# A change to a kernel

A Trainium2 kernel in raw Bass. Each change is traced through the code before it is run; then its result is given, and at the end why.

## The inputs

From the reference program:

~~~python
kernel_name = 'mk_xattn_ffn_d2_seqx_r4_788ec7'
~~~

The reference program's inputs, by name, type and shape:

~~~text
x: float32 [32, 128, 512]
ctx_2048: float32 [32, 128, 512]
L0_xattn_w: float32 [512]
L0_xattn_u: float32 [512]
L0_ffn_Wa: float32 [512, 1536]
L0_ffn_Wp: float32 [512, 512]
L0_ffn_w_std: float32 [16]
L0_ffn_w_rec: float32 [16]
L1_xattn_Wi: float32 [1536, 16]
L1_xattn_bi: float32 [16]
L1_xattn_Wf: float32 [1536, 16]
L1_xattn_bf: float32 [16]
L1_xattn_ln_scale: float32 [512]
L1_ffn_gate_w: float32 [512, 32]
L1_ffn_w_gate: float32 [32, 512, 192]
L1_ffn_w_up: float32 [32, 512, 192]
L1_ffn_w_down: float32 [32, 192, 512]
~~~

## The kernel

This version passes the check below. Parts that the changes do not touch are left out, as marked.

~~~python
from contextlib import ExitStack
import concourse.bass as bass
from concourse import mybir
F32 = mybir.dt.float32
BF16 = mybir.dt.bfloat16
F16 = mybir.dt.float16
U32 = mybir.dt.uint32
ALU = mybir.AluOpType
ACT = mybir.ActivationFunctionType
AX = mybir.AxisListType
P = 128
NEG = -1.0e30
K_SHIFT = 16.0
ROUND = 1.5 * 2.0 ** 23
U_CAP = 70.0
def build(nc, x, ctx_in, w, u, Wa, Wp, w_std, w_rec, Wi, bi, Wf, bf, ln_scale, gate_w, w_gate, w_up,
          w_down, out, NB=None, NE=None):
    B, T, D = x.shape
    H = w_std.shape[0]
    R = 8
    DH = D // H
    DS = DH - R
    KC = D // P
    E = gate_w.shape[1]
    INTER = w_gate.shape[2]
    I2 = INTER - P
    CAP = 2 * (B * T * 8 // E)
    assert T == P and H == 16 and DH == 32 and KC == 4 and E == 32 and INTER == 192
    nb, ne = NB or B, NE or E
    THRESH = 0.1
    QSCALE = float(DH) ** -0.5
    TOK = B * T
    GROUP = 2 * P
    SLOTS = E * CAP
    COLS = SLOTS // P
    WSC = 256.0
    acc_d = nc.dram_tensor("acc_scratch", [TOK + GROUP, D], F32, kind="Internal").ap()
    z_d = nc.dram_tensor("z_scratch", [TOK + GROUP, D], F32, kind="Internal").ap()
    slot_d = nc.dram_tensor("slot_scratch", [SLOTS + P, 2], U32, kind="Internal").ap()
    with ExitStack() as whole:
        def sem(name):
            return whole.enter_context(nc.semaphore(name))
        def sbw(name, shape, dt=F32):
            return whole.enter_context(nc.sbuf_tensor(name, shape, dt))
        ps = whole.enter_context(nc.psum_tensor("ps", [P, 8, 512], F32))
        counts = sbw("counts", [P, E], U32)
        with ExitStack() as ctx:
            def sb(name, shape, dt=F32):
                return ctx.enter_context(nc.sbuf_tensor(name, shape, dt))
# ... lines 50 to 113 left out
            on = sb("on", [P, D])
# ... lines 115 to 176 left out
            zero = sb("zero", [P, 2 * D])
# ... lines 178 to 184 left out
            act_step = sem("act_step")
            dve_step = sem("dve_step")
            pool_step = sem("pool_step")
# ... lines 188 to 259 left out
            scratch_set = sem("scratch_set")
# ... lines 261 to 279 left out
            def _(sp):
# ... lines 281 to 288 left out
                for k in range(KC):
                    for j, (c0, l0) in enumerate([(0, v_end), (q_end, ql_end)]):
                        sp.dma_start(wqk[:, k, j, :, 0:DS],
                                     wa_v[:, k, c0:c0 + H * DS].rearrange("p (h d) -> p h d", h=H)).then_inc(wa_loaded, 16)
                        sp.dma_start(wraw[:, (2 * k + j) * H * R:(2 * k + j + 1) * H * R],
                                     wa_v[:, k, l0:l0 + H * R]).then_inc(wa_loaded, 16)
                sp.dma_start(wv[:, :, :], wa_v[:, :, k_end:v_end]).then_inc(wa_loaded, 16)
                sp.dma_start(wp[:, :, :], Wp.rearrange("(k p) n -> p k n", p=P)).then_inc(wa_loaded, 16)
                sp.wait_ge(zeros_ready, 1)
                sp.sem_inc(zeros_ready, -1)
                for t_ in (acc_d, z_d):
                    sp.dma_start(t_[TOK:TOK + GROUP, :].rearrange("(p a) d -> p (a d)", p=P), zero[:, :])\
                      .then_inc(scratch_set, 16)
                sp.dma_start(slot_d[0:SLOTS, :].rearrange("(p s) c -> p (s c)", p=P), blank)\
                  .then_inc(scratch_set, 16)
                sp.wait_ge(masks_ready, 1)
                sp.sem_inc(masks_ready, -1)
                for a, (W_, c0) in enumerate([(Wi, 0), (Wf, 32)]):
                    v_ = W_.rearrange("(j k p) n -> p j k n", j=3, p=P)
                    for k in range(KC):
                        sp.dma_start(wg[:, 0, k, c0:c0 + H], v_[:, 0, k, :]).then_inc(wg_loaded, 16)
                        sp.dma_start(wg[:, 1, k, c0:c0 + H], v_[:, 1, k, :]).then_inc(wg_loaded, 16)
                        sp.dma_start(cm[:, a, 0, k * H:(k + 1) * H], v_[:, 2, k, :]).then_inc(wg_loaded, 16)
                sp.dma_start(gbias[0:H, :], bi.rearrange("(h a) -> h a", a=1)).then_inc(wg_loaded, 16)
                sp.dma_start(gbias[32:32 + H, :], bf.rearrange("(h a) -> h a", a=1)).then_inc(wg_loaded, 16)
                sp.dma_start(lnsc[:, :], ln_scale.partition_broadcast(P)).then_inc(wg_loaded, 16)
                sp.dma_start(gw[:, :, :], gate_w.rearrange("(k p) e -> p k e", p=P)).then_inc(wg_loaded, 16)
                def load_x(i):
                    sp.wait_ge(x_free, 1)
                    sp.sem_inc(x_free, -1)
                    sp.dma_start(xt[:, :], x[bass.ds(i, 1)].rearrange("a p d -> p (a d)")).then_inc(x_loaded, 16)
                def load_ctx(i):
                    sp.wait_ge(ct_free, 1)
                    sp.sem_inc(ct_free, -1)
                    sp.dma_start(ct[:, :], ctx_in[bass.ds(i, 1)].rearrange("a p d -> p (a d)")).then_inc(ctx_loaded, 16)
                def store(i):
                    sp.wait_ge(x3_go, 1)
                    sp.sem_inc(x3_go, -1)
                    sp.dma_start(acc_d[bass.ds(i * P, P), :], x3[:, :]).then_inc(x3_stored, 16)
                load_x(1)
                load_ctx(1)
# ... lines 330 to 343 left out
            def _(pool):
# ... lines 345 to 369 left out
                pool.affine_select(out=ind[:, :, :], in_=ind[:, :, :], compare_op=ALU.not_equal, fill=1.0, base=0,
                                   pattern=[[-1, 4], [-4, 4]], channel_multiplier=1).then_inc(pool_step, 1)
                pool.wait_ge(pool_step, 1)
                pool.sem_inc(pool_step, -1)
                pool.affine_select(out=bd[32:32 + H, :, :, :], in_=bd[32:32 + H, :, :, :],
                                   compare_op=ALU.not_equal, fill=1.0, base=0,
                                   pattern=[[-1, 4], [-4, 4], [0, T]], channel_multiplier=1).then_inc(pool_step, 1)
                pool.wait_ge(pool_step, 1)
                pool.sem_inc(pool_step, -1)
# ... lines 379 to 392 left out
                pool.iota(blank.bitcast(mybir.dt.int32).rearrange("p (a s c) -> p a s c", s=2, c=2)[:, :, :, 0],
                          pattern=[[0, COLS // 2], [P, 2]], base=TOK, channel_multiplier=1).then_inc(pool_step, 1)
                pool.wait_ge(pool_step, 1)
                pool.sem_inc(pool_step, -1)
# ... lines 397 to 407 left out
                def hold_ctx():
                    pool.wait_ge(ctx_used, 1)
                    pool.sem_inc(ctx_used, -1)
                    pool.tensor_copy(vTk[:, :, :], vT[:, :, :])
                    pool.tensor_copy(ctk[:, :], ct[:, :]).then_inc(pool_step, 1)
                    pool.wait_ge(pool_step, 1)
                    pool.sem_inc(pool_step, -1)
                    pool.sem_inc(ct_free, 1)
# ... lines 416 to 429 left out
                def second_residual():
# ... lines 431 to 436 left out
                    pool.sem_inc(x3_stored, -16)
                    pool.tensor_tensor(x3[:, :], x2[:, :], hw[:, :], ALU.add).then_inc(x3_ready, 1)
                def store_pairs():
                    pool.wait_ge(pairs_ready, 1)
                    pool.sem_inc(pairs_ready, -1)
                    for k in range(8):
                        pool.indirect_dma_start(out=slot_d[:, :], out_offset=bass.IndirectOffsetOnAxis(ap=slots[:, k:k + 1], axis=0),
                                                in_=pair[:, k, :], in_offset=None).then_inc(pairs_stored, 16)
                pool.wait_ge(tabs_ready, 1)
                pool.sem_inc(tabs_ready, -1)
                def pairs_done(n):
                    pool.wait_ge(pairs_stored, n * (16 * 8))
                    pool.sem_inc(pairs_free, 1)
                pool.wait_ge(scratch_set, 48)
                pool.sem_inc(scratch_set, -48)
                def step(ab, cd, pairs, ahead):
                    if ab:
                        hold_ctx()
                    if cd:
                        minus_running_max()
                    if ahead:
                        weigh_keys()
                    if pairs is not None:
                        store_pairs()
                    if ab:
                        spread_ctx()
                    if cd:
                        second_residual()
                    if pairs is not None:
                        pairs_done(pairs)
# ... lines 467 to 478 left out
            def _(act):
# ... lines 480 to 490 left out
                act.sem_inc(tab_parts, -1)
                act.activation(srl[:, 0:2, :], hs_[:, 0:2, :], ACT.Ln).then_inc(act_step, 1)
                act.wait_ge(act_step, 1)
                act.sem_inc(act_step, -1)
                act.activation(srl[:, 2:4, :], srl[:, 0:2, :], ACT.Exp, scale=0.5).then_inc(srs_ready, 1)
                def rstd_of(n, eps):
                    act.wait_ge((st0, st1, st2, st3)[n], 1)
                    act.sem_inc((st0, st1, st2, st3)[n], -1)
                    act.activation(lnv[n][:, :], mv[n][:, 1:2], ACT.Ln, bias=eps[:, :]).then_inc(act_step, 1)
                    act.wait_ge(act_step, 1)
                    act.sem_inc(act_step, -1)
                    act.activation(rstd[n][:, :], lnv[n][:, :], ACT.Exp, scale=-0.5).then_inc((rs0, rs1, rs2, rs3)[n], 1)
                def exp_k():
                    act.wait_ge(kT_ps, 1)
# ... lines 505 to 507 left out
                def vT_copy():
                    act.wait_ge(cT_ps, 1)
                    act.sem_inc(cT_ps, -1)
                    act.activation(vT[:, :, :].rearrange("p k t -> p (k t)"), ps[:, 0, :], ACT.Copy).then_inc(vT_ready, 1)
                def xnT_copy():
                    act.wait_ge(xnT_ps, 1)
                    act.sem_inc(xnT_ps, -1)
                    act.activation(xnT[:, :, :].rearrange("p k t -> p (k t)"), ps[:, 3, :], ACT.Copy).then_inc(xnT_ready, 1)
                def k_copy():
                    act.wait_ge(k_ps, 1)
                    act.sem_inc(k_ps, -1)
                    act.activation(ks[:, :, :].rearrange("p k t -> p (k t)"), ps[:, 1, :], ACT.Copy).then_inc(k_ready, 1)
                def v_copy():
                    act.wait_ge(v_ps, 1)
                    act.sem_inc(v_ps, -1)
                    act.activation(vs[:, :], ps[:, 2, :], ACT.Copy).then_inc(v_ready, 1)
                def exps(r):
                    act.wait_ge(nm_ready, 1)
# ... lines 526 to 537 left out
                def oT_copy():
                    act.wait_ge(oT_ps, 1)
                    act.sem_inc(oT_ps, -1)
                    act.activation(oT[:, :, :].rearrange("p k t -> p (k t)"), ps[:, 0, :], ACT.Copy).then_inc(oT_ready, 1)
                def qT_copy():
                    act.wait_ge(qT_ps, 1)
                    act.sem_inc(qT_ps, -1)
                    act.activation(qT[:, :, :].rearrange("p k t -> p (k t)"), ps[:, 4, :], ACT.Copy).then_inc(qT_ready, 1)
# ... lines 546 to 593 left out
                def step(ab, cd, before, ahead):
                    if cd:
                        rstd_of(2, eps5)
                        qT_copy()
                    if ab:
                        x1_copy()
                    if cd:
                        log_gates()
                    if ahead:
                        rstd_of(0, eps5)
                    if ab:
                        k_copy()
                    if ahead:
                        exp_k()
                        vT_copy()
                    if cd:
                        efm_part()
                        exp_log_d((0, 1))
                    if ab:
                        v_copy()
                    if cd:
                        exp_log_d((2, 3))
                    if ab:
                        exps(0)
                        exps(1)
                        exps(2)
                    if cd:
                        squares()
                    if ab:
                        pT_copy(1)
                    if cd:
                        head_rstd()
                    if ab:
                        exps(3)
                        pT_copy(3)
                    if ahead:
                        rstd_of(1, eps5)
                    if cd:
                        rstd_of(3, eps5)
                    if ahead:
                        xnT_copy()
                    if cd:
                        zT_copy(before)
                    if ab:
                        oT_copy()
                    if cd:
                        router_exp()
# ... lines 641 to 855 left out
            def _(dve):
# ... lines 857 to 907 left out
                def flat(t):
                    return t[:, :, :].rearrange("p k t -> p (k t)")
# ... lines 910 to 913 left out
                def key_norm():
                    norm(0, xt[:, :], kn[:, :], kn_ready)
# ... lines 916 to 1057 left out
                def wide(t, n):
                    return t[:, :].unsqueeze(2).to_broadcast([P, H, n])
# ... lines 1060 to 1176 left out
                def step(ab, cd, pairs, ahead):
                    if cd:
                        stats(2, x2[:, :])
                    if pairs:
                        take_places()
                    if cd:
                        norm(2, x2[:, :], qn[:, :], qn_ready)
                    if ab:
                        q_copy()
                    if ahead:
                        key_stats()
                    if pairs:
                        make_pairs()
                    if ahead:
                        key_norm()
                    if cd:
                        gate_sums()
                        decayed_scores((0, 1))
                    if ahead:
                        wkv_terms()
                        wkv_scans()
                    if cd:
                        decayed_scores((2, 3))
                    if ab:
                        row_max(0)
                        row_max(1)
                    if ahead:
                        wkv_ratio()
                    if cd:
                        normalize_heads()
                    if ab:
                        row_max(2)
                    if cd:
                        head_mean()
                    if ab:
                        pT_copy(0)
                        row_max(3)
                    if cd:
                        head_var()
                        head_norm()
                    if ab:
                        pT_copy(2)
                    if ahead:
                        first_residual()
                    if cd:
                        third_stats()
                    if ahead:
                        norm(1, x1n[:, :], xn[:, :], xn_ready)
                    if cd:
                        third_norm()
                    if ab:
                        divide_by_row_sums()
                    if cd:
                        router_max()
                        choose()
                    if ab:
                        add_attention()
                    if ahead:
                        dve.sem_inc(x1_go, 1)
# ... lines 1236 to 1251 left out
                dve.sem_inc(cnt_ps, -1)
                dve.tensor_scalar(cntf[:, :], ps[:, 7, 0:E], float(CAP), 1.0, ALU.min, ALU.max).then_inc(dve_step, 1)
                dve.wait_ge(dve_step, 1)
                dve.sem_inc(dve_step, -1)
# ... lines 1256 to 1261 left out
                dve.sem_inc(pairs_free, -1)
        with ExitStack() as ctx:
            def sb(name, shape, dt=F32):
                return ctx.enter_context(nc.sbuf_tensor(name, shape, dt))
            NGRP = CAP // GROUP
            USUAL = NGRP // 2 + 1
            ident = sb("ident2", [P, P])
            zero_i = sb("zero_i", [P, P])
            wst = sb("wst", [P, KC, 2 * INTER])
            wdst = sb("wdst", [P, 2, D])
            wh = sb("wh", [P, 2, KC, 2 * INTER], F16)
            wl = sb("wl", [P, 2, KC, 2 * INTER], F16)
            dh = sb("dh", [P, 2, 2, D], F16)
            dl = sb("dl", [P, 2, 2, D], F16)
            slot_t = sb("slot_t", [P, COLS, 2], U32)
            rare_rows = sb("rare_rows", [P, 2], U32)
            rows_now = sb("rows_now", [P, 2], U32)
            wts_now = sb("wts_now", [P, 2])
            m_add = sb("m_add", [P, 2], U32)
            xg = [sb(f"xg{b}", [P, 2, D]) for b in range(USUAL)]
            xh = sb("xh", [P, KC, GROUP], F16)
            xl = sb("xl", [P, KC, GROUP], F16)
            s1 = sb("s1", [P, GROUP])
            s2 = sb("s2", [I2, GROUP])
            h1 = sb("h1", [P, GROUP])
            h2 = sb("h2", [I2, GROUP])
            hh1 = sb("hh1", [P, GROUP], F16)
            hx2 = sb("hx2", [P, GROUP], F16)
            hl1 = sb("hl1", [P, GROUP], F16)
            y = sb("y", [P, 2, D])
            w_loaded = sem("w_loaded")
            w_staged = sem("w_staged")
            hi_ready = sem("hi_ready")
            hi_down_ready = sem("hi_down_ready")
            slots_loaded = sem("slots_loaded")
            wh_ready0 = sem("wh_ready0")
# ... lines 1298 to 1310 left out
            s_ready = sem("s_ready")
            hx2_ready = sem("hx2_ready")
            hh1_ready = sem("hh1_ready")
            hl1_ready = sem("hl1_ready")
            y_ps = sem("y_ps")
            wy_ready = [sem(f"wy_ready{h}") for h in range(2)]
            added = [sem(f"added{h}") for h in range(2)]
            copied = sem("copied")
            id_ready = sem("id_ready")
            slots_ready = sem("slots_ready")
            all_added = sem("all_added")
            wh_ready = (wh_ready0, wh_ready1)
            block2 = ctx.enter_context(nc.Block())
            def pairs_of_experts(eng, expert):
                with eng.Fori(0, ne // 2 - 1) as i:
                    for j in range(2):
                        expert(2 * i + j, j, True)
                for j in range(2):
                    expert(ne - 2 + j, j, j == 0)
            def count_of(eng, e):
                return eng.value_load(counts[0:1, bass.ds(e, 1)], min_val=1, max_val=CAP)
            def rolled_groups(eng, n, group):
                with eng.Fori(2, USUAL) as g:
                    with eng.If(n > g * GROUP):
                        group(g)
                with eng.If(n > USUAL * GROUP):
                    with eng.Fori(USUAL, NGRP) as g:
                        with eng.If(n > g * GROUP):
                            group(g)
            def written_out_groups(eng, n, group):
                for g in range(2, USUAL):
                    with eng.If(n > g * GROUP):
                        group(g, g)
                with eng.If(n > USUAL * GROUP):
                    with eng.Fori(USUAL, NGRP) as g:
                        with eng.If(n > g * GROUP):
                            group(g, 1)
            @block2.sync
            def _(sp):
                def load(e):
                    for src, c1_, c2_ in ((w_gate, 0, 2 * P), (w_up, P, 2 * P + I2)):
                        v_ = src[bass.ds(e, 1)].rearrange("a (k p) n -> p (a k) n", p=P)
                        sp.dma_start(wst[:, :, c1_:c1_ + P], v_[:, :, 0:P]).then_inc(w_loaded, 16)
                        sp.dma_start(wst[:, :, c2_:c2_ + I2], v_[:, :, P:INTER]).then_inc(w_loaded, 16)
                    v_ = w_down[bass.ds(e, 1)].rearrange("a i d -> (a i) d")
                    sp.dma_start(wdst[:, 0, :], v_[0:P, :]).then_inc(w_loaded, 16)
                    sp.dma_start(wdst[0:I2, 1, :], v_[P:INTER, :]).then_inc(w_loaded, 16)
                sp.dma_start(slot_t[:, :, :], slot_d[0:SLOTS, :].rearrange("(p s) c -> p s c", p=P)).then_inc(slots_loaded, 16)
                load(0)
                with sp.Fori(1, ne) as e:
                    sp.wait_ge(w_staged, 1)
                    sp.sem_inc(w_staged, -1)
                    load(e)
                sp.wait_ge(w_staged, 1)
                sp.sem_inc(w_staged, -1)
                sp.wait_ge(all_added, 1)
                sp.sem_inc(all_added, -1)
                sp.dma_start(out.rearrange("b t d -> (b t) d"), acc_d[0:TOK, :]).then_inc(copied, 16)
                sp.wait_ge(copied, 16)
            @block2.gpsimd
            def _(pool):
                def gather(b, rows):
                    pool.wait_ge(rows_free[b], 1)
                    pool.sem_inc(rows_free[b], -1)
                    for h in range(2):
                        pool.indirect_dma_start(out=xg[b][:, h, :], out_offset=None, in_=z_d[:, :],
                                                in_offset=bass.IndirectOffsetOnAxis(ap=rows(h), axis=0)).then_inc(landed[b], 16)
                def add_rows():
                    for h in range(2):
                        pool.wait_ge(wy_ready[h], 1)
                        pool.sem_inc(wy_ready[h], -1)
                        pool.indirect_dma_start(out=acc_d[:, :], out_offset=bass.IndirectOffsetOnAxis(ap=m_add[:, h:h + 1], axis=0),
                                                in_=y[:, h, :], in_offset=None, compute_op=ALU.add).then_inc(added[h], 16)
                def group(col, b):
                    gather(b, lambda h: slot_t[:, col + h, 0:1])
                    add_rows()
                def rare_group(col):
                    pool.tensor_copy(rare_rows[:, :], slot_t[:, bass.ds(col, 2), 0]).then_inc(pool_step, 1)
                    pool.wait_ge(pool_step, 1)
                    pool.sem_inc(pool_step, -1)
                    gather(1, lambda h: rare_rows[:, h:h + 1])
                    add_rows()
                def expert(e):
                    c0 = e * (CAP // P)
                    group(c0, 0)
                    group(c0 + 2, 1)
                    n = pool.value_load(counts[0:1, e:e + 1], min_val=1, max_val=CAP)
                    for g in range(2, USUAL):
                        with pool.If(n > g * GROUP):
                            group(c0 + 2 * g, g)
                    with pool.If(n > USUAL * GROUP):
                        with pool.Fori(USUAL, NGRP) as g:
                            with pool.If(n > g * GROUP):
                                rare_group(c0 + g * 2)
                pool.memset(zero_i[:, :], 0.0)
                for t_ in (hh1, hx2, hl1):
                    pool.memset(t_[:, :], 0.0)
                pool.memset(dh[:, 1, :, :], 0.0)
                pool.memset(dl[:, 1, :, :], 0.0)
                pool.memset(y[:, :, :], 0.0)
                pool.memset(wts_now[:, :], 0.0)
                for t_ in (m_add, rows_now):
                    pool.iota(t_[:, :].bitcast(mybir.dt.int32), pattern=[[P, 2]], base=TOK, channel_multiplier=1).then_inc(pool_step, 1)
                    pool.wait_ge(pool_step, 1)
                    pool.sem_inc(pool_step, -1)
                pool.affine_select(out=ident[:, :], in_=zero_i[:, :], compare_op=ALU.not_equal, fill=1.0, base=0,
                                   pattern=[[-1, P]], channel_multiplier=1).then_inc(pool_step, 1)
                pool.wait_ge(pool_step, 1)
                pool.sem_inc(pool_step, -1)
                pool.sem_inc(id_ready, 2)
                for b in range(USUAL):
                    pool.sem_inc(rows_free[b], 1)
                for h in range(2):
                    pool.sem_inc(wy_ready[h], 1)
                pool.wait_ge(slots_loaded, 16)
                pool.sem_inc(slots_loaded, -16)
                pool.sem_inc(slots_ready, 1)
                for e in range(ne):
                    expert(e)
                add_rows()
                add_rows()
            @block2.tensor
            def _(pe):
                n_landed = [pe.alloc_register(f"n_landed{b}") for b in range(USUAL)]
                for b in range(USUAL):
                    pe.reg_mov(n_landed[b], 0)
                def turn(b):
                    pe.reg_add(n_landed[b], n_landed[b], 32)
                    pe.wait_ge(landed[b], pe.snap(n_landed[b], min_val=32, max_val=32 * E * NGRP))
                    for bank, signal in ((0, rows_ps_act), (1, rows_ps_dve)):
                        for n in range(2):
# ... lines 1442 to 1446 left out
                def down(j, b=None):
                    pe.wait_ge(hx2_ready, 2)
                    pe.sem_inc(hx2_ready, -2)
                    for h in range(2):
                        o, t = ps[:, 5 + h, :], slice(h * P, h * P + P)
                        m = pe.matmul(o, hx2[:, t], dh[:, j, 1, :], start=True, stop=False)
                        if h == 0 and b is not None:
                            m.then_inc(rows_free[b], 1)
                        pe.matmul(o, hx2[0:I2, t], dl[0:I2, j, 1, :], start=False, stop=False)
                    pe.wait_ge(hh1_ready, 1)
                    pe.sem_inc(hh1_ready, -1)
                    for h in range(2):
                        o, t = ps[:, 5 + h, :], slice(h * P, h * P + P)
                        pe.matmul(o, hh1[:, t], dh[:, j, 0, :], start=False, stop=False)
                        pe.matmul(o, hh1[:, t], dl[:, j, 0, :], start=False, stop=False)
                    pe.wait_ge(hl1_ready, 1)
                    pe.sem_inc(hl1_ready, -1)
                    for h in range(2):
                        o, t = ps[:, 5 + h, :], slice(h * P, h * P + P)
                        pe.matmul(o, hl1[:, t], dh[:, j, 0, :], start=False, stop=True).then_inc(y_ps, 1)
                def gate_up(j):
                    def with_xh(c0, dst):
                        for k in range(KC):
                            pe.matmul(ps[:, dst, 0:GROUP], wh[:, j, k, c0:c0 + P], xh[:, k, :], start=(k == 0), stop=False)
                            pe.matmul(ps[:, dst, 0:GROUP], wl[:, j, k, c0:c0 + P], xh[:, k, :], start=False, stop=False)
                    def with_xl(c0, dst, signal):
                        for k in range(KC):
                            m = pe.matmul(ps[:, dst, 0:GROUP], wh[:, j, k, c0:c0 + P], xl[:, k, :], start=False,
# ... lines 1475 to 1487 left out
                    with_xl(P, 4, up_ps)
                def expert(e, j, more):
                    turn(0)
                    down(1 - j, 0)
                    pe.wait_ge(wh_ready[j], 1)
                    pe.sem_inc(wh_ready[j], -1)
                    gate_up(j)
                    def group(g, b):
                        turn(b)
                        down(j, b)
                        gate_up(j)
                    group(1, 1)
                    n = count_of(pe, e)
                    written_out_groups(pe, n, group)
# ... lines 1502 to 1504 left out
                pe.sem_inc(hh1_ready, 1)
                pe.sem_inc(hl1_ready, 1)
                pairs_of_experts(pe, expert)
                down(1)
            @block2.scalar
            def _(act):
                n_added = act.alloc_register("n_added")
                act.reg_mov(n_added, 0)
                def split_gate_up(j):
                    act.wait_ge(w_loaded, 96)
                    act.sem_inc(w_loaded, -96)
                    act.activation(wh[:, j, :, :], wst[:, :, :], ACT.Copy, scale=WSC).then_inc(hi_ready, 1)
                def split_down(j):
                    act.activation(dh[:, j, 0, :], wdst[:, 0, :], ACT.Copy, scale=WSC)
                    act.activation(dh[I2:2 * I2, j, 1, :], wdst[0:I2, 1, :], ACT.Copy, scale=WSC)
                    act.activation(dh[0:I2, j, 1, :], wdst[0:I2, 1, :], ACT.Copy, scale=WSC).then_inc(hi_down_ready, 1)
                def weigh():
                    act.reg_add(n_added, n_added, 16)
                    added_ = act.snap(n_added, min_val=16, max_val=16 * (E * NGRP + 2))
                    for h in range(2):
                        act.wait_ge(y_ps, 1)
                        act.sem_inc(y_ps, -1)
                        act.wait_ge(added[h], added_)
                        act.activation(m_add[:, h:h + 1], rows_now[:, h:h + 1], ACT.Copy)
                        act.activation(y[:, h, :], ps[:, 5 + h, :], ACT.Copy, scale=wts_now[:, h:h + 1]).then_inc((wy_ready[0], act_step)[h], 1)
                    act.wait_ge(act_step, 1)
                    act.sem_inc(act_step, -1)
                    act.sem_inc(wy_ready[1], 1)
                def note(col):
                    act.activation(rows_now[:, :], slot_t[:, bass.ds(col, 2), 0], ACT.Copy)
                    act.activation(wts_now[:, :], slot_t[:, bass.ds(col, 2), 1].bitcast(F32), ACT.Copy).then_inc(act_step, 1)
                    act.wait_ge(act_step, 1)
                    act.sem_inc(act_step, -1)
                def group(col, split=None):
                    act.wait_ge(rows_ps_act, 1)
                    act.sem_inc(rows_ps_act, -1)
                    act.activation(xh[:, 0:2, :], ps[:, 0, :].rearrange("p (k t) -> p k t", k=2), ACT.Copy).then_inc(xh_low_k, 1)
                    if split is not None:
                        split()
                    weigh()
                    note(col)
                    act.wait_ge(gate2_ps, 1)
                    act.sem_inc(gate2_ps, -1)
                    act.activation(s2[:, :], ps[0:I2, 3, 0:GROUP], ACT.Silu, scale=1.0 / WSC).then_inc(s2_ready, 1)
                    act.wait_ge(gate_ps, 1)
                    act.sem_inc(gate_ps, -1)
                    act.activation(s1[:, :], ps[:, 2, 0:GROUP], ACT.Silu, scale=1.0 / WSC).then_inc(s_ready, 1)
                def expert(e, j, more):
                    c0 = e * (CAP // P)
                    group(c0, (lambda: split_gate_up(1 - j)) if more else None)
                    group(c0 + 2, (lambda: split_down(1 - j)) if more else None)
                    n = count_of(act, e)
                    rolled_groups(act, n, lambda g: group(c0 + g * 2))
                act.preload_act_table_set("silu_and_others")
                split_gate_up(0)
                split_down(0)
                act.wait_ge(id_ready, 1)
                act.sem_inc(id_ready, -1)
                act.wait_ge(slots_ready, 1)
                act.sem_inc(slots_ready, -1)
                pairs_of_experts(act, expert)
                weigh()
                act.reg_add(n_added, n_added, 16)
                added_ = act.snap(n_added, min_val=16, max_val=16 * (E * NGRP + 2))
                for h in range(2):
                    act.wait_ge(added[h], added_)
                act.sem_inc(all_added, 1)
            @block2.vector
            def _(dve):
                def split_low(j):
                    dve.wait_ge(hi_ready, 1)
                    dve.sem_inc(hi_ready, -1)
                    dve.scalar_tensor_tensor(wl[:, j, :, :], wst[:, :, :], WSC, wh[:, j, :, :], ALU.mult, ALU.subtract)
                def split_low_down(j):
                    dve.wait_ge(hi_down_ready, 1)
                    dve.sem_inc(hi_down_ready, -1)
                    dve.scalar_tensor_tensor(dl[:, j, 0, :], wdst[:, 0, :], WSC, dh[:, j, 0, :], ALU.mult, ALU.subtract)
                    dve.scalar_tensor_tensor(dl[0:I2, j, 1, :], wdst[0:I2, 1, :], WSC, dh[0:I2, j, 1, :],
                                             ALU.mult, ALU.subtract).then_inc(dve_step, 1)
                    dve.wait_ge(dve_step, 1)
                    dve.sem_inc(dve_step, -1)
                    dve.sem_inc(wh_ready[j], 1)
                    dve.sem_inc(w_staged, 1)
                def gated(up, s, hi, hi_signal, full, low, low_signal):
                    dve.scalar_tensor_tensor(hi, up, 1.0 / WSC, s, ALU.mult, ALU.mult).then_inc(hi_signal, 1)
                    dve.scalar_tensor_tensor(full, up, 1.0 / WSC, s, ALU.mult, ALU.mult).then_inc(dve_step, 1)
                    dve.wait_ge(dve_step, 1)
                    dve.sem_inc(dve_step, -1)
                    dve.tensor_tensor(low, full, hi, ALU.subtract).then_inc(low_signal, 1)
                def group(split=None):
                    dve.wait_ge(rows_ps_dve, 1)
                    dve.sem_inc(rows_ps_dve, -1)
                    dve.tensor_copy(xh[:, 2:4, :], ps[:, 1, :].rearrange("p (k t) -> p k t", k=2)).then_inc(xh_high_k_pe, 1)
                    dve.wait_ge(xh_low_k, 1)
                    dve.sem_inc(xh_low_k, -1)
                    dve.sem_inc(xh_low_k_pe, 1)
                    dve.tensor_tensor(xl[:, 0:2, :], ps[:, 0, :].rearrange("p (k t) -> p k t", k=2), xh[:, 0:2, :],
                                      ALU.subtract).then_inc(dve_step, 1)
                    dve.wait_ge(dve_step, 1)
                    dve.sem_inc(dve_step, -1)
                    dve.tensor_tensor(xl[:, 2:4, :], ps[:, 1, :].rearrange("p (k t) -> p k t", k=2), xh[:, 2:4, :],
                                      ALU.subtract).then_inc(xl_ready, 1)
                    if split is not None:
                        split()
                    dve.wait_ge(s2_ready, 1)
                    dve.sem_inc(s2_ready, -1)
                    gated(ps[I2:2 * I2, 3, 0:GROUP], s2[:, :], hx2[0:I2, :], hx2_ready, h2[:, :], hx2[I2:2 * I2, :], hx2_ready)
                    dve.wait_ge(s_ready, 1)
                    dve.sem_inc(s_ready, -1)
                    dve.wait_ge(up_ps, 1)
                    dve.sem_inc(up_ps, -1)
                    gated(ps[:, 4, 0:GROUP], s1[:, :], hh1[:, :], hh1_ready, h1[:, :], hl1[:, :], hl1_ready)
                def expert(e, j, more):
                    group((lambda: split_low(1 - j)) if more else None)
                    group((lambda: split_low_down(1 - j)) if more else None)
                    n = count_of(dve, e)
                    rolled_groups(dve, n, lambda g: group())
                split_low(0)
                split_low_down(0)
                pairs_of_experts(dve, expert)
_INS = ['x', 'ctx_2048', 'L0_xattn_w', 'L0_xattn_u', 'L0_ffn_Wa', 'L0_ffn_Wp', 'L0_ffn_w_std', 'L0_ffn_w_rec',
        'L1_xattn_Wi', 'L1_xattn_bi', 'L1_xattn_Wf', 'L1_xattn_bf', 'L1_xattn_ln_scale', 'L1_ffn_gate_w',
        'L1_ffn_w_gate', 'L1_ffn_w_up', 'L1_ffn_w_down']
def kernel(**inputs):
# ... lines 1629 to 1634 left out
    for name in _INS:
        a = _np.ascontiguousarray(inputs[name])
        arrays[f"in_{name}_dram"] = a
        args.append(nc.dram_tensor(f"in_{name}_dram", a.shape, _mybir.dt.from_np(a.dtype), kind="ExternalInput").ap())
    out = nc.dram_tensor("out_0_dram", (32, 128, 512), _mybir.dt.float32, kind="ExternalOutput").ap()
# ... lines 1640 to 1643 left out
~~~

## The check

Each version is built for the chip and then run in the instruction-level simulator with its race detector on. The run must end, and the outputs must be finite and agree with the reference within bounds. A version can fail by a data race, a semaphore race, a deadlock, NaN or inf, wrong values, a read of memory that it has not written, or a refusal by the build. The simulator fills memory that was never written with NaN and refuses most reads of bytes that still belong to an earlier tile.

## Change 1, to the kernel above

~~~diff
--- before.py
+++ after.py
@@ -34,7 +34,7 @@
     SLOTS = E * CAP
     COLS = SLOTS // P
     WSC = 256.0
-    acc_d = nc.dram_tensor("acc_scratch", [TOK + GROUP, D], F32, kind="Internal").ap()
+    acc_d = nc.dram_tensor("acc_scratch", [TOK + 3 * GROUP, D], F32, kind="Internal").ap()
     z_d = nc.dram_tensor("z_scratch", [TOK + GROUP, D], F32, kind="Internal").ap()
     slot_d = nc.dram_tensor("slot_scratch", [SLOTS + P, 2], U32, kind="Internal").ap()
     with ExitStack() as whole:
@@ -296,8 +296,8 @@
                 sp.dma_start(wp[:, :, :], Wp.rearrange("(k p) n -> p k n", p=P)).then_inc(wa_loaded, 16)
                 sp.wait_ge(zeros_ready, 1)
                 sp.sem_inc(zeros_ready, -1)
-                for t_ in (acc_d, z_d):
-                    sp.dma_start(t_[TOK:TOK + GROUP, :].rearrange("(p a) d -> p (a d)", p=P), zero[:, :])\
+                for t_, n in ((acc_d, 0), (acc_d, 1), (acc_d, 2), (z_d, 0)):
+                    sp.dma_start(t_[TOK + n * GROUP:TOK + (n + 1) * GROUP, :].rearrange("(p a) d -> p (a d)", p=P), zero[:, :])\
                       .then_inc(scratch_set, 16)
                 sp.dma_start(slot_d[0:SLOTS, :].rearrange("(p s) c -> p (s c)", p=P), blank)\
                   .then_inc(scratch_set, 16)
@@ -447,8 +447,8 @@
                 def pairs_done(n):
                     pool.wait_ge(pairs_stored, n * (16 * 8))
                     pool.sem_inc(pairs_free, 1)
-                pool.wait_ge(scratch_set, 48)
-                pool.sem_inc(scratch_set, -48)
+                pool.wait_ge(scratch_set, 80)
+                pool.sem_inc(scratch_set, -80)
                 def step(ab, cd, pairs, ahead):
                     if ab:
                         hold_ctx()
@@ -1265,19 +1265,19 @@
                 return ctx.enter_context(nc.sbuf_tensor(name, shape, dt))
             NGRP = CAP // GROUP
             USUAL = NGRP // 2 + 1
+            YBUF = 3
             ident = sb("ident2", [P, P])
             zero_i = sb("zero_i", [P, P])
-            wst = sb("wst", [P, KC, 2 * INTER])
+            wst = sb("wst", [P, KC, 2, INTER])
             wdst = sb("wdst", [P, 2, D])
             wh = sb("wh", [P, 2, KC, 2 * INTER], F16)
             wl = sb("wl", [P, 2, KC, 2 * INTER], F16)
             dh = sb("dh", [P, 2, 2, D], F16)
             dl = sb("dl", [P, 2, 2, D], F16)
             slot_t = sb("slot_t", [P, COLS, 2], U32)
-            rare_rows = sb("rare_rows", [P, 2], U32)
             rows_now = sb("rows_now", [P, 2], U32)
             wts_now = sb("wts_now", [P, 2])
-            m_add = sb("m_add", [P, 2], U32)
+            m_add = sb("m_add", [P, YBUF, 2], U32)
             xg = [sb(f"xg{b}", [P, 2, D]) for b in range(USUAL)]
             xh = sb("xh", [P, KC, GROUP], F16)
             xl = sb("xl", [P, KC, GROUP], F16)
@@ -1288,7 +1288,7 @@
             hh1 = sb("hh1", [P, GROUP], F16)
             hx2 = sb("hx2", [P, GROUP], F16)
             hl1 = sb("hl1", [P, GROUP], F16)
-            y = sb("y", [P, 2, D])
+            y = sb("y", [P, YBUF, 2, D])
             w_loaded = sem("w_loaded")
             w_staged = sem("w_staged")
             hi_ready = sem("hi_ready")
@@ -1314,13 +1314,16 @@
             hl1_ready = sem("hl1_ready")
             y_ps = sem("y_ps")
             wy_ready = [sem(f"wy_ready{h}") for h in range(2)]
-            added = [sem(f"added{h}") for h in range(2)]
+            added = [[sem(f"added{k}_{h}") for h in range(2)] for k in range(YBUF)]
             copied = sem("copied")
             id_ready = sem("id_ready")
             slots_ready = sem("slots_ready")
             all_added = sem("all_added")
             wh_ready = (wh_ready0, wh_ready1)
             block2 = ctx.enter_context(nc.Block())
+            PARTS = ((0, 2 * P, 0, P), (2 * P, 2 * INTER, P, INTER))
+            def in_parts(t, j, c0, c1):
+                return t[:, j, :, c0:c1].rearrange("p k (s n) -> p k s n", s=2)
             def pairs_of_experts(eng, expert):
                 with eng.Fori(0, ne // 2 - 1) as i:
                     for j in range(2):
@@ -1329,14 +1332,8 @@
                     expert(ne - 2 + j, j, j == 0)
             def count_of(eng, e):
                 return eng.value_load(counts[0:1, bass.ds(e, 1)], min_val=1, max_val=CAP)
-            def rolled_groups(eng, n, group):
-                with eng.Fori(2, USUAL) as g:
-                    with eng.If(n > g * GROUP):
-                        group(g)
-                with eng.If(n > USUAL * GROUP):
-                    with eng.Fori(USUAL, NGRP) as g:
-                        with eng.If(n > g * GROUP):
-                            group(g)
+            def y_buffer(g):
+                return YBUF - 1 if g == 0 else g % 2
             def written_out_groups(eng, n, group):
                 for g in range(2, USUAL):
                     with eng.If(n > g * GROUP):
@@ -1348,10 +1345,8 @@
             @block2.sync
             def _(sp):
                 def load(e):
-                    for src, c1_, c2_ in ((w_gate, 0, 2 * P), (w_up, P, 2 * P + I2)):
-                        v_ = src[bass.ds(e, 1)].rearrange("a (k p) n -> p (a k) n", p=P)
-                        sp.dma_start(wst[:, :, c1_:c1_ + P], v_[:, :, 0:P]).then_inc(w_loaded, 16)
-                        sp.dma_start(wst[:, :, c2_:c2_ + I2], v_[:, :, P:INTER]).then_inc(w_loaded, 16)
+                    for n, src in enumerate((w_gate, w_up)):
+                        sp.dma_start(wst[:, :, n, :], src[bass.ds(e, 1)].rearrange("a (k p) n -> p (a k) n", p=P)).then_inc(w_loaded, 16)
                     v_ = w_down[bass.ds(e, 1)].rearrange("a i d -> (a i) d")
                     sp.dma_start(wdst[:, 0, :], v_[0:P, :]).then_inc(w_loaded, 16)
                     sp.dma_start(wdst[0:I2, 1, :], v_[P:INTER, :]).then_inc(w_loaded, 16)
@@ -1375,42 +1370,60 @@
                     for h in range(2):
                         pool.indirect_dma_start(out=xg[b][:, h, :], out_offset=None, in_=z_d[:, :],
                                                 in_offset=bass.IndirectOffsetOnAxis(ap=rows(h), axis=0)).then_inc(landed[b], 16)
-                def add_rows():
+                n_added = [pool.alloc_register(f"n_scattered{k}") for k in range(YBUF)]
+                for k in range(YBUF):
+                    pool.reg_mov(n_added[k], 0)
+                def scatter(k, h):
+                    pool.indirect_dma_start(out=acc_d[:, :], out_offset=bass.IndirectOffsetOnAxis(ap=m_add[:, k, h:h + 1], axis=0),
+                                            in_=y[:, k, h, :], in_offset=None, compute_op=ALU.add).then_inc(added[k][h], 16)
+                def add_rows(k):
+                    pool.reg_add(n_added[k], n_added[k], 16)
                     for h in range(2):
                         pool.wait_ge(wy_ready[h], 1)
                         pool.sem_inc(wy_ready[h], -1)
-                        pool.indirect_dma_start(out=acc_d[:, :], out_offset=bass.IndirectOffsetOnAxis(ap=m_add[:, h:h + 1], axis=0),
-                                                in_=y[:, h, :], in_offset=None, compute_op=ALU.add).then_inc(added[h], 16)
-                def group(col, b):
+                        scatter(k, h)
+                def first_scatter(k):
+                    pool.reg_add(n_added[k], n_added[k], 16)
+                    for h in range(2):
+                        scatter(k, h)
+                def earlier_experts_added():
+                    n_ = [pool.snap(n_added[k], min_val=16, max_val=16 * (E * NGRP + 2)) for k in range(YBUF)]
+                    for k in range(YBUF):
+                        for h in range(2):
+                            pool.wait_ge(added[k][h], n_[k])
+                def gather_group(e, g, b):
+                    col = e * (CAP // P) + 2 * g
                     gather(b, lambda h: slot_t[:, col + h, 0:1])
-                    add_rows()
-                def rare_group(col):
-                    pool.tensor_copy(rare_rows[:, :], slot_t[:, bass.ds(col, 2), 0]).then_inc(pool_step, 1)
-                    pool.wait_ge(pool_step, 1)
-                    pool.sem_inc(pool_step, -1)
-                    gather(1, lambda h: rare_rows[:, h:h + 1])
-                    add_rows()
                 def expert(e):
-                    c0 = e * (CAP // P)
-                    group(c0, 0)
-                    group(c0 + 2, 1)
+                    gather_group(e, 1, 1)
+                    add_rows(y_buffer(0))
                     n = pool.value_load(counts[0:1, e:e + 1], min_val=1, max_val=CAP)
-                    for g in range(2, USUAL):
+                    with pool.If(n > 2 * GROUP):
+                        gather_group(e, 2, 2)
+                    if e + 1 < ne:
+                        gather_group(e + 1, 0, 0)
+                    earlier_experts_added()
+                    add_rows(y_buffer(1))
+                    for g in range(2, USUAL - 1):
                         with pool.If(n > g * GROUP):
-                            group(c0 + 2 * g, g)
-                    with pool.If(n > USUAL * GROUP):
-                        with pool.Fori(USUAL, NGRP) as g:
-                            with pool.If(n > g * GROUP):
-                                rare_group(c0 + g * 2)
+                            with pool.If(n > (g + 1) * GROUP):
+                                gather_group(e, g + 1, g + 1)
+                            add_rows(y_buffer(g))
+                    with pool.If(n > (USUAL - 1) * GROUP):
+                        add_rows(y_buffer(USUAL - 1))
+                    for g in range(USUAL, NGRP):
+                        with pool.If(n > g * GROUP):
+                            gather_group(e, g, 1)
+                            add_rows(y_buffer(g))
                 pool.memset(zero_i[:, :], 0.0)
                 for t_ in (hh1, hx2, hl1):
                     pool.memset(t_[:, :], 0.0)
                 pool.memset(dh[:, 1, :, :], 0.0)
                 pool.memset(dl[:, 1, :, :], 0.0)
-                pool.memset(y[:, :, :], 0.0)
+                pool.memset(y[:, :, :, :], 0.0)
                 pool.memset(wts_now[:, :], 0.0)
-                for t_ in (m_add, rows_now):
-                    pool.iota(t_[:, :].bitcast(mybir.dt.int32), pattern=[[P, 2]], base=TOK, channel_multiplier=1).then_inc(pool_step, 1)
+                for n, t_ in enumerate((rows_now[:, :], m_add[:, 0, :], m_add[:, 1, :], m_add[:, 2, :])):
+                    pool.iota(t_.bitcast(mybir.dt.int32), pattern=[[P, 2]], base=TOK + n % 3 * GROUP, channel_multiplier=1).then_inc(pool_step, 1)
                     pool.wait_ge(pool_step, 1)
                     pool.sem_inc(pool_step, -1)
                 pool.affine_select(out=ident[:, :], in_=zero_i[:, :], compare_op=ALU.not_equal, fill=1.0, base=0,
@@ -1420,15 +1433,16 @@
                 pool.sem_inc(id_ready, 2)
                 for b in range(USUAL):
                     pool.sem_inc(rows_free[b], 1)
-                for h in range(2):
-                    pool.sem_inc(wy_ready[h], 1)
+                first_scatter(y_buffer(0))
                 pool.wait_ge(slots_loaded, 16)
                 pool.sem_inc(slots_loaded, -16)
                 pool.sem_inc(slots_ready, 1)
+                gather_group(0, 0, 0)
+                first_scatter(1)
+                first_scatter(0)
                 for e in range(ne):
                     expert(e)
-                add_rows()
-                add_rows()
+                add_rows(y_buffer(0))
             @block2.tensor
             def _(pe):
                 n_landed = [pe.alloc_register(f"n_landed{b}") for b in range(USUAL)]
@@ -1508,25 +1522,32 @@
                 down(1)
             @block2.scalar
             def _(act):
-                n_added = act.alloc_register("n_added")
-                act.reg_mov(n_added, 0)
+                n_added = [act.alloc_register(f"n_added{k}") for k in range(YBUF)]
+                for k in range(YBUF):
+                    act.reg_mov(n_added[k], 0)
                 def split_gate_up(j):
-                    act.wait_ge(w_loaded, 96)
-                    act.sem_inc(w_loaded, -96)
-                    act.activation(wh[:, j, :, :], wst[:, :, :], ACT.Copy, scale=WSC).then_inc(hi_ready, 1)
+                    act.wait_ge(w_loaded, 64)
+                    act.sem_inc(w_loaded, -64)
+                    for c0, c1, n0, n1 in PARTS:
+                        a = act.activation(in_parts(wh, j, c0, c1), wst[:, :, :, n0:n1], ACT.Copy, scale=WSC)
+                    a.then_inc(hi_ready, 1)
                 def split_down(j):
                     act.activation(dh[:, j, 0, :], wdst[:, 0, :], ACT.Copy, scale=WSC)
                     act.activation(dh[I2:2 * I2, j, 1, :], wdst[0:I2, 1, :], ACT.Copy, scale=WSC)
                     act.activation(dh[0:I2, j, 1, :], wdst[0:I2, 1, :], ACT.Copy, scale=WSC).then_inc(hi_down_ready, 1)
-                def weigh():
-                    act.reg_add(n_added, n_added, 16)
-                    added_ = act.snap(n_added, min_val=16, max_val=16 * (E * NGRP + 2))
+                def all_scattered(k):
+                    act.reg_add(n_added[k], n_added[k], 16)
+                    n_ = act.snap(n_added[k], min_val=16, max_val=16 * (E * NGRP + 2))
+                    for h in range(2):
+                        act.wait_ge(added[k][h], n_)
+                def weigh(k):
+                    all_scattered(k)
+                    act.activation(m_add[:, k, :], rows_now[:, :], ACT.Copy)
                     for h in range(2):
                         act.wait_ge(y_ps, 1)
                         act.sem_inc(y_ps, -1)
-                        act.wait_ge(added[h], added_)
-                        act.activation(m_add[:, h:h + 1], rows_now[:, h:h + 1], ACT.Copy)
-                        act.activation(y[:, h, :], ps[:, 5 + h, :], ACT.Copy, scale=wts_now[:, h:h + 1]).then_inc((wy_ready[0], act_step)[h], 1)
+                        act.activation(y[:, k, h, :], ps[:, 5 + h, :], ACT.Copy, scale=wts_now[:, h:h + 1])\
+                           .then_inc((wy_ready[0], act_step)[h], 1)
                     act.wait_ge(act_step, 1)
                     act.sem_inc(act_step, -1)
                     act.sem_inc(wy_ready[1], 1)
@@ -1535,13 +1556,13 @@
                     act.activation(wts_now[:, :], slot_t[:, bass.ds(col, 2), 1].bitcast(F32), ACT.Copy).then_inc(act_step, 1)
                     act.wait_ge(act_step, 1)
                     act.sem_inc(act_step, -1)
-                def group(col, split=None):
+                def group(col, k, split=None):
                     act.wait_ge(rows_ps_act, 1)
                     act.sem_inc(rows_ps_act, -1)
                     act.activation(xh[:, 0:2, :], ps[:, 0, :].rearrange("p (k t) -> p k t", k=2), ACT.Copy).then_inc(xh_low_k, 1)
                     if split is not None:
                         split()
-                    weigh()
+                    weigh(k)
                     note(col)
                     act.wait_ge(gate2_ps, 1)
                     act.sem_inc(gate2_ps, -1)
@@ -1551,10 +1572,13 @@
                     act.activation(s1[:, :], ps[:, 2, 0:GROUP], ACT.Silu, scale=1.0 / WSC).then_inc(s_ready, 1)
                 def expert(e, j, more):
                     c0 = e * (CAP // P)
-                    group(c0, (lambda: split_gate_up(1 - j)) if more else None)
-                    group(c0 + 2, (lambda: split_down(1 - j)) if more else None)
+                    group(c0, y_buffer(0), (lambda: split_gate_up(1 - j)) if more else None)
+                    group(c0 + 2, y_buffer(1), (lambda: split_down(1 - j)) if more else None)
                     n = count_of(act, e)
-                    rolled_groups(act, n, lambda g: group(c0 + g * 2))
+                    with act.Fori(1, NGRP // 2) as two:
+                        for g in range(2):
+                            with act.If(n > two * (2 * GROUP) + g * GROUP):
+                                group(c0 + two * 4 + 2 * g, y_buffer(2 + g))
                 act.preload_act_table_set("silu_and_others")
                 split_gate_up(0)
                 split_down(0)
@@ -1563,18 +1587,18 @@
                 act.wait_ge(slots_ready, 1)
                 act.sem_inc(slots_ready, -1)
                 pairs_of_experts(act, expert)
-                weigh()
-                act.reg_add(n_added, n_added, 16)
-                added_ = act.snap(n_added, min_val=16, max_val=16 * (E * NGRP + 2))
-                for h in range(2):
-                    act.wait_ge(added[h], added_)
+                weigh(y_buffer(0))
+                for k in range(YBUF):
+                    all_scattered(k)
                 act.sem_inc(all_added, 1)
             @block2.vector
             def _(dve):
                 def split_low(j):
                     dve.wait_ge(hi_ready, 1)
                     dve.sem_inc(hi_ready, -1)
-                    dve.scalar_tensor_tensor(wl[:, j, :, :], wst[:, :, :], WSC, wh[:, j, :, :], ALU.mult, ALU.subtract)
+                    for c0, c1, n0, n1 in PARTS:
+                        dve.scalar_tensor_tensor(in_parts(wl, j, c0, c1), wst[:, :, :, n0:n1], WSC, in_parts(wh, j, c0, c1),
+                                                 ALU.mult, ALU.subtract)
                 def split_low_down(j):
                     dve.wait_ge(hi_down_ready, 1)
                     dve.sem_inc(hi_down_ready, -1)
@@ -1618,7 +1642,7 @@
                     group((lambda: split_low(1 - j)) if more else None)
                     group((lambda: split_low_down(1 - j)) if more else None)
                     n = count_of(dve, e)
-                    rolled_groups(dve, n, lambda g: group())
+                    written_out_groups(dve, n, lambda g, b: group())
                 split_low(0)
                 split_low_down(0)
                 pairs_of_experts(dve, expert)
~~~

### Trace

1. The hunks in order.
   - `acc_d` grows to `TOK + 3 * GROUP` rows. Block 1 zeroes three blocks of `acc_d` and one of `z_d`, and the `scratch_set` wait goes from 48 to 80.
   - `YBUF = 3` is new. `wst` becomes `[P, KC, 2, INTER]`, and `rare_rows` goes. `m_add`, `y` and `added` gain a buffer index k.
   - `PARTS`, `in_parts` and `y_buffer` are new, and `rolled_groups` goes.
   - `load` issues four DMAs.
   - Pool: registers `n_scattered{k}`, `scatter`, `first_scatter`, `earlier_experts_added`, gathers issued ahead, rare groups written out, and a changed iota and preamble.
   - ACT: `w_loaded` 64, a two-part split, `weigh(k)`, and a loop over pairs of groups.
   - DVE: a two-part `split_low`, and `written_out_groups`.

2. Sizes. TOK = 4096, CAP = 2 * (4096 * 8 / 32) = 2048, NGRP = 8, USUAL = 5, COLS = 512. `y` grows from 4096 to 12288 bytes per partition. With `xg` at 20480 and the weight tiles at 30 KiB, block 2's printed tiles stay around 80 KiB, far from the limit. Four semaphores are added; the full semaphore total is not printed.

3. Does `scratch_set` add up? Four zero DMAs and one slot DMA give 5 * 16 = 80, and pool waits for and subtracts 80. Each zero DMA covers 256 rows as `p (2 d)`, matching `zero [P, 2 * D]`. The last ends at TOK + 768, the size of `acc_d`; `z_d` receives only n = 0. Counts and bounds agree.

4. Weight layout. Matmuls read `wh` as gate 0:128, up 128:256, gate tail 256:320, up tail 320:384. `PARTS` maps (0, 256) with s = 2, n = 128 from `wst[:, :, s, 0:128]`, and (256, 384) with n = 64 from columns 128:192. s = 0 is gate, s = 1 is up, so the columns are the same. `load` now issues 2 + 2 = 4 DMAs, which is 64.

5. Are the split's operands legal? Each has free dims k, s, n: three. On `wh`, s and n are contiguous, giving [384, 4][1, 256]. On `wst` the k stride is 384 = 2 * 192, so k and s form one step, [192, 8][1, 128]. Every operand therefore reduces to two dims if the instruction had room for only two. The Trainium skill does not say how many dims this DVE instruction carries, nor is the builder's merging printed; some doubt remains about a refusal. All tiles start at partition 0, so there is no quadrant mismatch.

6. Is `hi_ready` on the second activation enough? The Trainium skill's PSUM page calls ScalarE's queue strict FIFO, and engine-attached increments fire on completion. ACT finishes part one ahead of part two, as in `split_down`, where three activations share one signal. DVE's two low parts precede `split_low_down`, whose `dve_step` wait comes ahead of `w_staged`. `wst` is not reloaded early.

7. Initial scatters. The iota bases are: rows_now TOK, m_add[0] TOK + 256, m_add[1] TOK + 512, and m_add[2] TOK again (3 % 3 = 0). The three first scatters hit disjoint pad blocks. Each iota is waited for, and the `affine_select` wait follows the `y` memset on every core. Each raises `added[k][h]` to 16. The removed `wy_ready` presets belonged to the first scatter, which now does not wait; the pairing holds.

8. Expert 0 by hand.
   - PE takes `turn(0)` on `landed[0]` = 32, supplied by the preamble's `gather_group(0, 0, 0)`.
   - ACT group 0 runs `weigh(2)`: it waits `added[2][h]` ≥ 16, writes `m_add[2]` from `rows_now` (pads) and `y[2]` with weight 0, then raises `wy_ready`.
   - Pool gathers group 1, then `add_rows(2)` makes n_added[2] = 32.
   - It gathers group 2 if n > 512, then expert 1's group 0. `rows_free[0]` was raised by the same `down` that produced the `y_ps` just consumed, so this cannot stick.
   - `earlier_experts_added` waits 16, 16, 32. Then comes `add_rows(1)`.

9. Middle groups. ACT's loop with two = 1..3 and g = 0..1 visits groups 2..7 at column c0 + 4*two + 2g. The last is c0 + 14; 496 + 14 + 2 = 512 is in bounds. Buffers run 0, 1, 0, 1, 0, 1. Pool uses y_buffer(g) = g % 2 for g ≥ 2, likewise. Group 4 is gathered within group 3's branch if n > 1024, and groups 5..7 use `xg[1]`, as PE's `group(g, 1)` does. DVE's `written_out_groups` tests the same bounds. Trip counts match on all four engines.

10. Can ACT deadlock by waiting for `added[k]` ahead of `y_ps`? At group 3, `weigh(1)` needs the scatter of group 1. Pool issued it after `earlier_experts_added`, which depends only on DMAs already issued. No cycle arises. ACT can raise `wy_ready[0]` to 2 while pool is busy gathering. Both increments come from ACT in order and pool takes them in that order; `y_ps` already works so.

11. Are `m_add` and `y` reused safely? `all_scattered(k)` waits both halves before either tile is rewritten. Only one DMA per `added[k][h]` is in flight, so 16 * count means landed, as the Trainium skill's DMA page requires.

12. Accumulates in flight together. The DMA page warns that an accumulate beside another access of the same bytes loses additions. Buffer 2's add carries the previous expert's last group, concurrent with that expert's other groups, whose tokens should be distinct. The first add carrying expert e's tokens is `add_rows(1)`, and all older scatters are awaited ahead of it. So cross-expert duplicates are ordered.

13. Pads: normally only an expert's last executed group holds TOK + p rows. If n ≤ 256, groups 0 and 1 both hold them and their scatters may overlap on pad rows. These rows never reach `out`, so values are safe, but a strict detector could object on such data. Average count is 1024. The router and `choose` lines are partly left out, so the counts cannot be settled.

14. The end. `add_rows(2)` on pool matches ACT's final `weigh(2)`. For each k, N weighs leave ACT at 16N and `all_scattered` then asks 16(N + 1), the initial scatter included. `all_added` therefore covers every scatter ahead of the output copy.

15. Weighing. No printed line leads to a failure. The riskiest new access is the overlapping accumulate scatters into `acc_d`, closed across experts by `pool.wait_ge(added[k][h], n_[k])` before `add_rows(y_buffer(1))`. Residual doubts are overlapping pad rows for a small expert and the multi-dim DVE operands. The forecast is a pass.

Verdict before the run: it passes the check (chance of passing: 84 in 100).

### Result

The version passed the check. It also gave the right result on a Trainium2 chip.

## Why change 1 passed

A near version failed with a data race:

~~~text
RaceCondition: Single-core race (core 0)
READ(acc_scratch) without proper synchronization with prior op WRITE(acc_scratch) that updates added2_0 to 16, but this READ only waited on added2_0 >= 0. Both are SDMA packets (numbered per (queue, engine) ring, over the whole run, in the order their producers registered them): prior is packet #256 on SWDGE queue 0 (qPoolDynamic) engine 0; current is packet #260 on SWDGE queue 0 (qPoolDynamic) engine 0: same ring (engine 0), but no packet from #256 up to (not including) #260 carries DMB, and a bit on the later packet itself orders nothing before it. Remedy: DMB on the earlier packet (or one b [cut]
[cut]
~~~

From that version to this one:

~~~diff
--- before.py
+++ after.py
@@ -35,5 +35,5 @@
     COLS = SLOTS // P
     WSC = 256.0
-    acc_d = nc.dram_tensor("acc_scratch", [TOK + GROUP, D], F32, kind="Internal").ap()
+    acc_d = nc.dram_tensor("acc_scratch", [TOK + 3 * GROUP, D], F32, kind="Internal").ap()
     z_d = nc.dram_tensor("z_scratch", [TOK + GROUP, D], F32, kind="Internal").ap()
     slot_d = nc.dram_tensor("slot_scratch", [SLOTS + P, 2], U32, kind="Internal").ap()
@@ -297,6 +297,6 @@
                 sp.wait_ge(zeros_ready, 1)
                 sp.sem_inc(zeros_ready, -1)
-                for t_ in (acc_d, z_d):
-                    sp.dma_start(t_[TOK:TOK + GROUP, :].rearrange("(p a) d -> p (a d)", p=P), zero[:, :])\
+                for t_, n in ((acc_d, 0), (acc_d, 1), (acc_d, 2), (z_d, 0)):
+                    sp.dma_start(t_[TOK + n * GROUP:TOK + (n + 1) * GROUP, :].rearrange("(p a) d -> p (a d)", p=P), zero[:, :])\
                       .then_inc(scratch_set, 16)
                 sp.dma_start(slot_d[0:SLOTS, :].rearrange("(p s) c -> p (s c)", p=P), blank)\
@@ -448,6 +448,6 @@
                     pool.wait_ge(pairs_stored, n * (16 * 8))
                     pool.sem_inc(pairs_free, 1)
-                pool.wait_ge(scratch_set, 48)
-                pool.sem_inc(scratch_set, -48)
+                pool.wait_ge(scratch_set, 80)
+                pool.sem_inc(scratch_set, -80)
                 def step(ab, cd, pairs, ahead):
                     if ab:
@@ -1423,6 +1423,6 @@
                 pool.memset(y[:, :, :, :], 0.0)
                 pool.memset(wts_now[:, :], 0.0)
-                for t_ in [m_add[:, k, :] for k in range(YBUF)] + [rows_now[:, :]]:
-                    pool.iota(t_.bitcast(mybir.dt.int32), pattern=[[P, 2]], base=TOK, channel_multiplier=1).then_inc(pool_step, 1)
+                for n, t_ in enumerate((rows_now[:, :], m_add[:, 0, :], m_add[:, 1, :], m_add[:, 2, :])):
+                    pool.iota(t_.bitcast(mybir.dt.int32), pattern=[[P, 2]], base=TOK + n % 3 * GROUP, channel_multiplier=1).then_inc(pool_step, 1)
                     pool.wait_ge(pool_step, 1)
                     pool.sem_inc(pool_step, -1)
~~~

The delicate place is the preamble, where `first_scatter(y_buffer(0))`, `first_scatter(1)` and `first_scatter(0)` issue accumulating DMAs into `acc_d` with no wait on an `added` semaphore between them. The iota line keeps them apart with `base=TOK + n % 3 * GROUP`. With TOK = 4096 and GROUP = 256, `m_add[0]` starts at 4352, `m_add[1]` at 4608 and `m_add[2]` at 4096, each covering 256 rows. `acc_d` has `TOK + 3 * GROUP` rows. Four zero DMAs plus the slot DMA give the 80 that pool waits for.

The near version gave every `m_add` buffer `base=TOK`, so all three scatters accumulated into rows 4096 to 4351. Its message shows an unordered READ of `acc_scratch` after the WRITE that takes `added2_0` to 16. The prior is the buffer 2 scatter with h = 0; the current access is likely `first_scatter(1)`. The deciding rule is in the message and in the Trainium skill's DMA page: an accumulate reads its destination and writes it later, and sharing a queue does not make a later read wait for an earlier write.

Later scatters rely on other lines. `all_scattered(k)` precedes any rewrite of buffer k, so the first `add_rows` scatter at 4096, which still adds zeros, follows the initial one there. `earlier_experts_added()` precedes `add_rows(y_buffer(1))`, which separates experts.

The trace in hindsight. The forecast was right. Step 7 decided it: it worked out the three bases and found disjoint pad blocks, exactly what the near version lacked. Steps 12 and 14 closed the cross-expert adds and the final counts.

Step 13 is false at one value: "If n ≤ 256, groups 0 and 1 both hold them". At n = 256 group 0 is full, so the true condition is n < 256.

Step 15 ranked the cross-expert adds as riskiest, while the near failure lay in the initial pad rows. The build and run settle step 5's operand doubt for this builder. No race was reported on step 13's pad overlap for this input; an expert with n < 256 is not shown to have been run. That step rested on the partly left-out router and `choose` lines.

To carry over. When one accumulate buffer becomes several and their priming scatters are issued without waits, work out the destination rows of each and check that they are disjoint or ordered by a completion wait, even if the rows are padding and the added data is zero.
